# A change to a kernel

A Trainium2 kernel in Tile for eight cores. Each change is traced through the code before it is run; then its result is given, and at the end why.

## The inputs

From the reference program:

~~~python
kernel_name = 'mk_hybrid_d1_jaxref_r4_ee0142'
~~~

The reference program's inputs, by name, type and shape, before any split over the cores:

~~~text
L0_attn_a_batch: bfloat16 [2, 2048, 256]
L0_attn_a_W_qkv: bfloat16 [256, 768]
L0_attn_a_u_qkv: bfloat16 [768]
L0_attn_a_sigma_qkv: bfloat16 [1]
L0_attn_a_W_proj: bfloat16 [256, 256]
L0_attn_a_u_proj: bfloat16 [256]
L0_attn_a_sigma_proj: bfloat16 [1]
L0_attn_b_W1: bfloat16 [256, 256]
L0_attn_b_b1: bfloat16 [256]
L0_attn_b_W2: bfloat16 [16, 256]
L0_attn_b_b2: bfloat16 [16]
L0_attn_b_W3: bfloat16 [16, 256]
L0_attn_b_b3: bfloat16 [16]
L0_attn_b_A: bfloat16 [256, 16]
L0_ffn_gate_w: bfloat16 [8, 256]
L0_ffn_gate_b: bfloat16 [8]
L0_ffn_w1: bfloat16 [8, 256, 256]
L0_ffn_b1: bfloat16 [8, 256]
L0_ffn_w3: bfloat16 [8, 256, 256]
L0_ffn_b3: bfloat16 [8, 256]
L0_ffn_w2: bfloat16 [8, 256, 256]
L0_ffn_b2: bfloat16 [8, 256]
L0_ffn_ws1: bfloat16 [512, 256]
L0_ffn_bs1: bfloat16 [512]
L0_ffn_ws3: bfloat16 [512, 256]
L0_ffn_bs3: bfloat16 [512]
L0_ffn_ws2: bfloat16 [256, 512]
L0_ffn_bs2: bfloat16 [256]
~~~

## The kernel

This version passes the check below.

~~~python
from contextlib import ExitStack
import concourse.bass as bass
from concourse import mybir
from concourse.mybir import ActivationFunctionType as AF
from concourse.mybir import AluOpType as ALU
BF = mybir.dt.bfloat16
F32 = mybir.dt.float32
FH = mybir.dt.float16
PX = "L0_"
E = mybir.EngineType
def input_shard_spec():
    every = ("core_a", "core_b", "hbm")
    spec = {}
    for n in ("w1", "w2", "w3"):
        spec[PX + "ffn_" + n] = (every, None, None)
    for n in ("ffn_b1", "ffn_b3", "ffn_ws1", "ffn_ws3", "ffn_ws2", "attn_b_W1"):
        spec[PX + n] = (every, None)
    for n in ("ffn_bs1", "ffn_bs3", "attn_b_b1"):
        spec[PX + n] = (every,)
    return spec
def bcast(ap, axis, n):
    shape = list(ap.shape)
    new = ap.unsqueeze(axis)
    return new.to_broadcast(shape[:axis] + [n] + shape[axis:])
def kernel(tc, ins, outs):
    nc = tc.nc
    out = outs[0]
    I = {k[3:]: v for k, v in ins.items()}
    es = ExitStack()
    with es:
        const = es.enter_context(tc.sbuf_pool(name="const", bufs=1))
        wk = es.enter_context(tc.sbuf_pool(name="wk", bufs=2))
        pp = es.enter_context(tc.sbuf_pool(name="pp", bufs=4))
        psS = es.enter_context(tc.psum_pool(name="psS", bufs=3))
        psA = es.enter_context(tc.psum_pool(name="psA", bufs=1))
        psB = es.enter_context(tc.psum_pool(name="psB", bufs=3))
        psY = es.enter_context(tc.psum_pool(name="psY", bufs=1))
        creg = nc.sync.partition_id()
        x = I["attn_a_batch"]
        xk = const.tile([128, 4, 256], BF, name="xk")
        xo = const.tile([128, 4, 256], BF, name="xo")
        xkv = x.rearrange("b (h r p) d -> r h p b d", h=2, r=8)
        xov = x.rearrange("b (h i c) d -> c h i b d", h=2, c=8)
        wqkv = const.tile([128, 2, 768], BF, name="wqkv")
        nc.scalar.dma_start(out=wqkv[:], in_=I["attn_a_W_qkv"][:, :].rearrange("(k p) n -> p k n", p=128))
        uq = const.tile([128, 768], BF, name="uq")
        for h in range(2):
            nc.sync.dma_start(out=xk[:, 2 * h : 2 * h + 2, :], in_=xkv[bass.ds(creg, 1), h].rearrange("o p b d -> (o p) b d"))
            nc.sync.dma_start(out=xo[:, 2 * h : 2 * h + 2, :], in_=xov[bass.ds(creg, 1), h].rearrange("o i b d -> (o i) b d"))
        nat = const.tile([128, 6, 256], BF, name="nat")
        bc = const.tile([128, 6], BF, name="bc")
        n2 = const.tile([128, 2, 256], BF, name="n2")
        n2s = const.tile([32, 512], BF, name="n2s")
        b2a = const.tile([9, 256], BF, name="b2a")
        wproj = const.tile([128, 2, 256], BF, name="wproj")
        up = const.tile([128, 256], BF, name="up")
        sg = const.tile([128, 2], BF, name="sg")
        nc.vector.memset(bc[:], 0.0)
        nc.vector.memset(nat[:, 5, :], 0.0)
        idf = const.tile([128, 128], F32, name="idf")
        ident = const.tile([128, 128], BF, name="ident")
        hident = const.tile([128, 128], FH, name="hident")
        identh = const.tile([128, 128], FH, name="identh")
        hm = const.tile([128, 8], F32, name="hm")
        ones = const.tile([128, 128], F32, name="ones")
        mhalf = const.tile([128, 4], F32, name="mhalf")
        nc.vector.memset(ones[:], 1.0)
        nc.vector.memset(mhalf[:], -0.5)
        warm = const.tile([128, 4], F32, name="warm")
        nc.scalar.activation(out=warm[:], in_=mhalf[:], func=AF.Exp)
        with tc.manual_schedule(engines={E.Pool}):
            nc.gpsimd.memset(idf[:], 1.0)
            nc.gpsimd.affine_select(out=idf[:], in_=idf[:], pattern=[[1, 128]], compare_op=ALU.is_equal, fill=0.0, base=0, channel_multiplier=-1)
            for eng, dst, src in (
                (nc.gpsimd, nat[:, 0:2, :], I["ffn_w1"][0].rearrange("(m p) d -> p m d", p=128)),
                (nc.gpsimd, nat[:, 2:4, :], I["ffn_w3"][0].rearrange("(m p) d -> p m d", p=128)),
                (nc.gpsimd, n2[:], I["ffn_w2"][0].rearrange("(m p) d -> p m d", p=128)),
                (nc.gpsimd, nat[0:64, 4, :], I["ffn_ws1"][:, :]),
                (nc.gpsimd, nat[64:128, 4, :], I["ffn_ws3"][:, :]),
                (nc.scalar, n2s[:], I["ffn_ws2"][:, :]),
                (nc.scalar, nat[0:32, 5, :], I["attn_b_W1"][:, :]),
                (nc.scalar, uq[:], I["attn_a_u_qkv"][None, :].to_broadcast([128, 768])),
                (nc.scalar, sg[:, 0:1], I["attn_a_sigma_qkv"][None, :].to_broadcast([128, 1])),
                (nc.scalar, sg[:, 1:2], I["attn_a_sigma_proj"][None, :].to_broadcast([128, 1])),
                (nc.scalar, bc[:, 0:2], I["ffn_b1"][0].rearrange("(m p) -> p m", p=128)),
                (nc.scalar, bc[:, 2:4], I["ffn_b3"][0].rearrange("(m p) -> p m", p=128)),
                (nc.scalar, bc[0:64, 4:5], I["ffn_bs1"][:].rearrange("(p o) -> p o", o=1)),
                (nc.scalar, bc[64:128, 4:5], I["ffn_bs3"][:].rearrange("(p o) -> p o", o=1)),
                (nc.sync, nat[32:48, 5, :], I["attn_b_W2"][:, :]),
                (nc.sync, nat[48:64, 5, :], I["attn_b_W3"][:, :]),
                (nc.sync, nat[64:72, 5, :], I["ffn_gate_w"][:, :]),
                (nc.sync, bc[0:32, 5:6], I["attn_b_b1"][:].rearrange("(p o) -> p o", o=1)),
                (nc.sync, bc[32:48, 5:6], I["attn_b_b2"][:].rearrange("(p o) -> p o", o=1)),
                (nc.sync, bc[48:64, 5:6], I["attn_b_b3"][:].rearrange("(p o) -> p o", o=1)),
                (nc.sync, bc[64:72, 5:6], I["ffn_gate_b"][:].rearrange("(p o) -> p o", o=1)),
                (nc.sync, wproj[:], I["attn_a_W_proj"][:, :].rearrange("(k p) n -> p k n", p=128)),
                (nc.sync, up[:], I["attn_a_u_proj"][None, :].to_broadcast([128, 256])),
                (nc.sync, b2a[0:8, :], I["ffn_b2"][:, :]),
                (nc.sync, b2a[8:9, :], I["ffn_bs2"][None, :]),
            ):
                eng.dma_start(out=dst, in_=src)
        nc.vector.tensor_copy(ident[:], idf[:])
        nc.vector.tensor_copy(identh[:], idf[:])
        mk8 = const.tile([128, 8, 16], BF, name="mk8")
        mask = const.tile([128, 16], BF, name="mask")
        cg = nc.gpsimd.partition_id()
        def make_mask():
            nc.gpsimd.memset(hm[:], 1.0)
            nc.gpsimd.affine_select(out=hm[:], in_=hm[:], pattern=[[-16, 8]], compare_op=ALU.is_ge, fill=0.0, base=0, channel_multiplier=1)
            nc.gpsimd.affine_select(out=hm[:], in_=hm[:], pattern=[[16, 8]], compare_op=ALU.is_ge, fill=0.0, base=15, channel_multiplier=-1)
            nc.gpsimd.memset(mk8[:], 1.0)
            nc.gpsimd.affine_select(out=mk8[:], in_=mk8[:], pattern=[[1, 8], [8, 16]], compare_op=ALU.is_ge, fill=0.0, base=0, channel_multiplier=-1)
            nc.gpsimd.tensor_copy(mask[:], mk8[:, bass.ds(cg, 1), :].rearrange("p o i -> p (o i)"))
        def spectral_v(w, u, n):
            v = const.tile([128, 2], F32, name="spv%d" % n)
            vb = const.tile([128, 2], BF, name="spvb%d" % n)
            junk = wk.tile([128, 768], BF, name="spj", bufs=1)
            for k in range(2):
                nc.vector.tensor_tensor_reduce(out=junk[:, 0:n], in0=w[:, k, :], in1=u[:], scale=1.0, scalar=0.0, op0=ALU.mult, op1=ALU.add, accum_out=v[:, k : k + 1])
            nc.vector.tensor_copy(vb[:], v[:])
            return vb
        def spectral_s(w, vb, n):
            m = n // 128
            pw = psB.tile([128, 8], F32, name="pw", tag="b")
            for c in range(m):
                for k in range(2):
                    nc.tensor.matmul(pw[:, c : c + 1], lhsT=w[:, k, 128 * c : 128 * c + 128], rhs=vb[:, k : k + 1], start=(k == 0), stop=(k == 1))
            cols = const.tile([128, 2], F32, name="spc%d" % n)
            sq = wk.tile([128, 8], F32, name="spsq", bufs=1)
            sq2 = wk.tile([128, 2], F32, name="spsq2", bufs=1)
            wv = wk.tile([128, 8], F32, name="spwv", bufs=1)
            nc.vector.tensor_tensor_reduce(out=sq2[:], in0=vb[:], in1=vb[:], scale=1.0, scalar=0.0, op0=ALU.mult, op1=ALU.add, accum_out=cols[:, 1:2])
            nc.vector.tensor_copy(wv[:, 0:m], pw[:, 0:m])
            nc.vector.tensor_tensor_reduce(out=sq[:, 0:m], in0=wv[:, 0:m], in1=wv[:, 0:m], scale=1.0, scalar=0.0, op0=ALU.mult, op1=ALU.add, accum_out=cols[:, 0:1])
            pc = psB.tile([128, 2], F32, name="pc", tag="b")
            nc.tensor.matmul(pc[:], lhsT=ones[:], rhs=cols[:], start=True, stop=True)
            return pc
        def spectral_r(pc, n):
            tot = const.tile([128, 2], F32, name="spt%d" % n)
            nc.vector.tensor_copy(tot[:], pc[:])
            rr = const.tile([128, 1], F32, name="spr%d" % n)
            nc.vector.reciprocal(rr[:], tot[:, 0:1])
            nc.vector.tensor_mul(rr[:], rr[:], tot[:, 1:2])
            return rr
        sgf = const.tile([128, 2], F32, name="sgf")
        qs = const.tile([128, 1], F32, name="qs")
        def ln_stats(srcs, nt):
            mv = wk.tile([128, 4, 2], F32, name="mv", bufs=4)
            ve = wk.tile([128, 4], F32, name="ve", bufs=4)
            rs = wk.tile([128, 4], F32, name="rs", bufs=4)
            st = wk.tile([128, 4, 6], F32, name="st", bufs=4)
            for t in range(nt):
                nc.vector.bn_stats(out=st[:, t, :], in_=srcs[t])
            for t in range(nt):
                nc.vector.bn_aggr(out=mv[:, t, :], in_=st[:, t, :])
            nc.vector.tensor_scalar_add(ve[:, 0:nt], mv[:, 0:nt, 1], 1e-5)
            nc.gpsimd.tensor_tensor(out=rs[:, 0:nt], in0=ve[:, 0:nt], in1=mhalf[:, 0:nt], op=ALU.pow)
            return mv, rs
        def norm(dst, src, mv, rs, t):
            nc.vector.tensor_scalar(out=dst, in0=src, scalar1=mv[:, t, 0:1], scalar2=rs[:, t : t + 1], op0=ALU.subtract, op1=ALU.mult)
        def ln_norm(src, mv, rs):
            pt = psB.tile([128, 2, 2, 128], BF, name="pt", tag="b")
            for t in range(2):
                xn = wk.tile([128, 256], BF, name="xn", bufs=4)
                norm(xn[:], src[:, t, :], mv, rs, t)
                for k in range(2):
                    nc.tensor.transpose(pt[:, k, t, :], xn[:, 128 * k : 128 * k + 128], ident[:])
            return pt
        KVW = 528
        xkT = const.tile([128, 2, 256], BF, name="xkT")
        xoT = const.tile([128, 2, 256], BF, name="xoT")
        kvs = const.tile([128, 4, KVW], BF, name="kvs")
        kv0 = const.tile([128, 8, KVW], BF, name="kv0")
        kv1 = const.tile([128, 8, KVW], BF, name="kv1")
        kv23 = const.tile([128, 8, 2, KVW], BF, name="kv23")
        QB = const.tile([128, 2, 8, 512], BF, name="QB")
        qt = const.tile([128, 2, 256], BF, name="qt")
        nc.vector.memset(kvs[:, :, 256:KVW].rearrange("p t (h d) -> p t h d", d=17)[:, :, :, 16:17], 1.0)
        def tile_kv(b, kt):
            if kt >= 8:
                return kv23[:, kt - 8, b, :]
            return (kv0, kv1)[b][:, kt, :]
        def k_mm(h):
            pk = psB.tile([128, 2, 256], F32, name="pk", tag="b")
            for m in range(2):
                for k in range(2):
                    nc.tensor.matmul(pk[:, m, :], lhsT=wqkv[:, k, 256 + 128 * m : 384 + 128 * m], rhs=xkT[:, k, :], start=(k == 0), stop=(k == 1))
            nc.scalar.copy(kvs[:, 2 * h : 2 * h + 2, 0:256].rearrange("p t (m i) -> p t m i", m=2), pk[:].rearrange("p m (t i) -> p t m i", t=2))
        def v_mm(h):
            pv = psB.tile([128, 2, 256], F32, name="pv", tag="b")
            for t in range(2):
                for k in range(2):
                    c = 128 * t
                    nc.tensor.matmul(pv[:, t, :], lhsT=xkT[:, k, c : c + 128], rhs=wqkv[:, k, 512:768], start=(k == 0), stop=(k == 1))
            (nc.vector.tensor_copy if h else nc.scalar.copy)(kvs[:, 2 * h : 2 * h + 2, 256:KVW].rearrange("p t (h d) -> p t h d", d=17)[:, :, :, 0:16], pv[:].rearrange("p t (h d) -> p t h d", d=16))
        def q_mm(h):
            pq = psS.tile([128, 2, 256], F32, name="pq", tag="s")
            for m in range(2):
                for k in range(2):
                    nc.tensor.matmul(pq[:, m, :], lhsT=wqkv[:, k, 128 * m : 128 * m + 128], rhs=xoT[:, k, :], start=(k == 0), stop=(k == 1))
            nc.scalar.mul(qt[:], pq[:], qs[:])
        def q_mask(m, c0, c1):
            for h in range(8):
                if m == 0:
                    nc.vector.tensor_scalar_mul(QB[:, m, h, c0:c1], qt[:, m, :], hm[:, h : h + 1])
                else:
                    nc.scalar.mul(QB[:, m, h, c0:c1], qt[:, m, :], hm[:, h : h + 1])
        Pd = {}
        for mm in range(1, 8):
            for m in range(2):
                Pd[mm, m] = const.tile([128, 8, 128], BF, name="pd%d%d" % (mm, m))
                nc.vector.memset(Pd[mm, m][:, :, 0 : 16 * mm], 0.0)
        DEPTH = 2
        def attention(slots):
            pend = []
            pieces = []
            acc = {}
            def score(s, kt, m):
                b, h = s % 2, s // 2
                diag = kt >= 8 * h
                mm = kt - 8 * h if diag else 0
                lo = 16 * mm
                w = 128 - lo
                P = Pd[mm, m] if lo else pp.tile([128, 8, 128], BF, name="P")
                for hf in range(2):
                    S = psS.tile([128, 512], F32, name="S", tag="s")
                    nc.tensor.matmul(S[:, 0 : 4 * w], lhsT=tile_kv(b, kt)[:, 128 * m : 128 * m + 128], rhs=QB[:, m, 4 * hf : 4 * hf + 4, 128 * s + lo : 128 * s + 128], start=True, stop=True)
                    nc.scalar.activation(out=P[:, 4 * hf : 4 * hf + 4, lo:128], in_=S[:, 0 : 4 * w].rearrange("p (b i) -> p b i", b=4), func=AF.Exp)
                if diag:
                    nc.gpsimd.tensor_tensor(out=P[:, :, lo : lo + 16], in0=P[:, :, lo : lo + 16], in1=bcast(mask[:], 1, 8), op=ALU.mult)
                return P
            def pv(s, kt, m, P):
                if s not in acc:
                    acc[s] = psA.tile([128, 16, 18], F32, name="acc", tag="acc")
                    nc.vector.memset(acc[s][:], 0.0)
                for h in range(8):
                    nc.tensor.matmul(acc[s][:, 8 * m + h, 0:17], lhsT=P[:, h, :], rhs=tile_kv(s % 2, kt)[:, 256 + 17 * (8 * m + h) : 273 + 17 * (8 * m + h)], start=False, stop=(kt == 8 * (s // 2) + 7), skip_group_check=True)
                if kt == 8 * (s // 2) + 7 and m == 1:
                    pieces.extend(proj(s, acc[s]))
            def advance():
                if pend and len(pend) > DEPTH:
                    pv(*pend.pop(0))
                elif pieces:
                    pass
                if pieces:
                    pieces.pop(0)()
            for s in slots:
                for kt in range(8 * (s // 2) + 8):
                    for m in range(2):
                        pend.append((s, kt, m, score(s, kt, m)))
                        advance()
                        yield
            while pend:
                pv(*pend.pop(0))
                yield
            while pieces:
                pieces.pop(0)()
                yield
        cpr = const.tile([128, 1], F32, name="cpr")
        rqp = const.tile([128, 1], F32, name="rqp")
        NPK = 1984
        pk = const.tile([128, NPK], FH, name="pk")
        W = const.tile([128, 8, NPK], FH, name="W")
        Ws = const.tile([128, 4, 512], FH, name="Ws")
        loc = const.tile([128, 2, 40], FH, name="loc")
        cen = const.tile([128, 6, 256], FH, name="cen")
        def center(i):
            nc.vector.tensor_scalar(out=cen[:, i, 0:255], in0=nat[:, i, 0:255], scalar1=nat[:, i, 255:256], scalar2=None, op0=ALU.subtract)
        def prep_weights():
            pd = psB.tile([128, 2, 2, 128], BF, name="pdw", tag="b")
            for mi in range(2):
                for md in range(2):
                    nc.tensor.transpose(pd[:, mi, md, :], n2[:, md, 128 * mi : 128 * mi + 128], ident[:])
            nc.scalar.copy(pk[:, 1024:1536], pd[:].rearrange("p a b i -> p (a b i)"))
            pds = psB.tile([128, 4, 32], BF, name="pds", tag="b")
            for c in range(4):
                nc.tensor.transpose(pds[:, c, :], n2s[:, 128 * c : 128 * c + 128], ident[0:32, 0:32])
            nc.scalar.mul(pk[:, 1792:1920], pds[:].rearrange("p c o -> p (c o)"), 0.5)
            pt = psB.tile([128, 2, 4, 128], FH, name="ptw", tag="b")
            for i in range(4):
                for k in range(2):
                    nc.tensor.transpose(pt[:, k, i, :], cen[:, i, 128 * k : 128 * k + 128], identh[:])
            nc.scalar.copy(pk[:, 0:1024], pt[:].rearrange("p k i c -> p (k i c)"))
            pt2 = psB.tile([128, 2, 2, 128], FH, name="ptw2", tag="b")
            for i in range(2):
                for k in range(2):
                    nc.tensor.transpose(pt2[:, i, k, :], cen[:, 4 + i, 128 * k : 128 * k + 128], identh[:])
            nc.scalar.copy(pk[:, 1536:1792], pt2[:, 0].rearrange("p k c -> p (k c)"))
            nc.scalar.copy(pk[:, 1920:1984].rearrange("p (k c) -> p k c", k=2), pt2[:, 1, :, 0:32])
            nc.vector.tensor_copy(loc[:], pt2[:, 1, :, 32:72])
        def up_w(u, a, m, k):
            if u < 8:
                c = 512 * k + 256 * a + 128 * m
                return W[:, u, c : c + 128]
            c = 128 * (2 * (u - 8) + m)
            return Ws[:, 2 * k + a, c : c + 128]
        def down_w(u, m):
            if u < 8:
                return W[:, u, 1024 + 256 * m : 1280 + 256 * m]
            c = 1792 + 32 * (2 * (u - 8) + m)
            return W[:, :, c : c + 32]
        xf = const.tile([128, 4, 256], F32, name="xf")
        xa_bufs = []
        for i in range(4):
            t = const.tile([128, 256], FH, name="xa%d" % i)
            nc.vector.memset(t[:, 255:256], 1.0)
            xa_bufs.append(t)
        l_bufs, g_bufs = [], []
        for i in range(2):
            t = const.tile([128, 16], F32, name="lg%d" % i)
            nc.vector.memset(t[:], -3.0e38)
            l_bufs.append(t)
            t = const.tile([128, 16], FH, name="gg%d" % i)
            nc.vector.memset(t[:], 1.0)
            g_bufs.append(t)
        cnt = {"xa": 0, "g": 0}
        phase = {"attention": True}
        def ln_aug(xs):
            mv, rs = ln_stats([xs], 1)
            xa = xa_bufs[cnt["xa"] % 4]
            cnt["xa"] += 1
            norm(xa[:, 0:255], xs[:, 0:255], mv, rs, 0)
            for _ in range(3 if phase["attention"] else 5):
                yield False
            pt = psB.tile([128, 2, 128], FH, name="pta", tag="b")
            for k in range(2):
                nc.tensor.transpose(pt[:, k, :], xa[:, 128 * k : 128 * k + 128], identh[:])
            xT = wk.tile([128, 2, 128], FH, name="xT", bufs=3)
            nc.vector.tensor_copy(xT[:], pt[:])
            yield True
            return xT, mv, rs
        ready = {}
        def proj(s, acc):
            st = {}
            def normalise():
                rd = wk.tile([128, 16, 1], F32, name="rd")
                nc.vector.reciprocal(rd[:], acc[:, :, 16:17])
                st["A"] = wk.tile([128, 16, 16], BF, name="A")
                nc.vector.tensor_tensor(out=st["A"][:], in0=acc[:, :, 0:16], in1=rd[:].to_broadcast([128, 16, 16]), op=ALU.mult)
            def turn():
                Af = st["A"][:].rearrange("p h d -> p (h d)")
                pt = psB.tile([128, 2, 128], BF, name="ptA", tag="b")
                for k in range(2):
                    nc.tensor.transpose(pt[:, k, :], Af[:, 128 * k : 128 * k + 128], ident[:])
                st["AT"] = wk.tile([128, 2, 128], BF, name="AT")
                nc.vector.tensor_copy(st["AT"][:], pt[:])
            def project():
                po = psB.tile([128, 256], F32, name="po", tag="b")
                for k in range(2):
                    nc.tensor.matmul(po[:], lhsT=st["AT"][:, k, :], rhs=wproj[:, k, :], start=(k == 0), stop=(k == 1))
                nc.vector.scalar_tensor_tensor(out=xf[:, s, :], in0=po[:], scalar=cpr[:], in1=xo[:, s, :], op0=ALU.mult, op1=ALU.add)
                ready[s] = True
            return [normalise, turn, project]
        ybank = psY.tile([128, 2, 256], F32, name="ybank")
        def moe(s, dst):
            xs = xf[:, s, :]
            xT, _, _ = yield from ln_aug(xs)
            y = ybank[:, s % 2, :]
            nc.vector.memset(y, 0.0)
            pl = psB.tile([128, 8], F32, name="pl", tag="b")
            for k in range(2):
                nc.tensor.matmul(pl[:], lhsT=xT[:, k, :], rhs=loc[:, k, 32:40], start=(k == 0), stop=(k == 1))
            i = cnt["g"] % 2
            cnt["g"] += 1
            lg, gg = l_bufs[i], g_bufs[i]
            nc.vector.tensor_copy(lg[:, 0:8], pl[:])
            m8 = wk.tile([128, 8], F32, name="m8")
            nc.vector.max(out=m8[:], in_=lg[:, 0:8])
            ls = wk.tile([128, 8], F32, name="ls")
            nc.vector.tensor_scalar(out=ls[:], in0=lg[:, 0:8], scalar1=m8[:, 0:1], scalar2=None, op0=ALU.subtract)
            ee = wk.tile([128, 8], F32, name="ee")
            sm = wk.tile([128, 1], F32, name="sm")
            nc.scalar.activation(out=ee[:], in_=ls[:], func=AF.Exp, accum_out=sm[:])
            nc.vector.memset(m8[:, 2:8], -3.0e38)
            lr = wk.tile([128, 16], F32, name="lr")
            nc.vector.match_replace(out=lr[:], in_to_replace=m8[:], in_values=lg[:], imm_value=-3.2e38)
            sel = wk.tile([128, 8], F32, name="sel")
            nc.vector.tensor_tensor(out=sel[:], in0=lr[:, 0:8], in1=lg[:, 0:8], op=ALU.not_equal)
            rsm = wk.tile([128, 1], F32, name="rsm")
            nc.vector.reciprocal(rsm[:], sm[:])
            nc.vector.scalar_tensor_tensor(out=gg[:, 0:8], in0=ee[:], scalar=rsm[:], in1=sel[:], op0=ALU.mult, op1=ALU.mult)
            def up_unit(u):
                tail = not phase["attention"]
                pool, tag = (psS, "s") if tail and u % 2 else (psB, "b")
                ab = pool.tile([128, 2, 256], F32, name="ab", tag=tag)
                for a in range(2):
                    for m in range(2):
                        for k in range(2):
                            nc.tensor.matmul(ab[:, a, 128 * m : 128 * m + 128], lhsT=up_w(u, a, m, k), rhs=xT[:, k, :], start=(k == 0), stop=(k == 1))
                t = wk.tile([128, 256], FH, name="t", bufs=5)
                nc.scalar.activation(out=t[:], in_=ab[:, 0, :], func=AF.Tanh, scale=0.5)
                bsrc = ab[:, 1, :]
                if tail:
                    bt = wk.tile([128, 256], FH, name="bt", bufs=5)
                    nc.scalar.copy(bt[:], bsrc)
                    bsrc = bt[:]
                p1 = wk.tile([128, 256], FH, name="p1", bufs=5)
                nc.vector.scalar_tensor_tensor(out=p1[:], in0=t[:], scalar=1.0, in1=ab[:, 0, :], op0=ALU.add, op1=ALU.mult)
                p2 = wk.tile([128, 2, 128], FH, name="p2", bufs=6)
                nc.vector.tensor_tensor(out=p2[:].rearrange("p a b -> p (a b)"), in0=p1[:], in1=bsrc, op=ALU.mult)
                return p2
            def down(u, uu, last):
                for m in range(2):
                    nc.tensor.matmul(y, lhsT=uu[:, m, :], rhs=down_w(u, m), start=False, stop=last and m == 1, skip_group_check=True)
            G = wk.tile([128, 8, 128], FH, name="G")
            def gates(e4):
                pg = psB.tile([128, 4, 128], F32, name="pgb", tag="b")
                for e in range(4):
                    ee_ = 4 * e4 + e
                    nc.tensor.matmul(pg[:, e, :], lhsT=gg[:, ee_ : ee_ + 1].to_broadcast([128, 128]), rhs=hident[:], start=True, stop=True)
                nc.scalar.copy(G[:, 4 * e4 : 4 * e4 + 4, :], pg[:])
            pend = []
            held = []
            def emit(u):
                p2 = up_unit(u)
                if u >= 8:
                    pend.append((u, p2))
                else:
                    held.append((u, p2))
            def weigh():
                while held:
                    u, p2 = held.pop(0)
                    uu = wk.tile([128, 2, 128], FH, name="uu", bufs=5)
                    eng = nc.vector if u % 2 else nc.gpsimd
                    eng.tensor_tensor(out=uu[:], in0=p2[:], in1=bcast(G[:, u, :], 1, 2), op=ALU.mult)
                    pend.append((u, uu))
            def retire():
                u, uu = pend.pop(0)
                down(u, uu, u == 7)
            emit(8)
            yield True
            emit(9)
            yield True
            emit(0)
            yield True
            retire()
            emit(1)
            yield True
            gates(0)
            weigh()
            retire()
            yield True
            gates(1)
            pgt = psB.tile([16, 128], FH, name="pgt", tag="b")
            nc.tensor.transpose(pgt[:], gg[:], identh[:])
            gt = wk.tile([16, 128], FH, name="gt")
            nc.vector.tensor_copy(gt[:], pgt[:])
            emit(2)
            weigh()
            yield True
            emit(3)
            weigh()
            retire()
            yield True
            nc.tensor.matmul(y, lhsT=gt[0:9, :], rhs=b2a[:], start=False, stop=False, skip_group_check=True)
            for u in range(4, 8):
                emit(u)
                weigh()
                retire()
                yield True
            while pend:
                retire()
                yield True
            nc.vector.tensor_tensor(out=dst, in0=xs, in1=y, op=ALU.add)
        def ssm(s):
            xs = xf[:, s, :]
            xT, mv, rs = yield from ln_aug(xs)
            xn = wk.tile([128, 256], F32, name="xnf")
            norm(xn[:], xs, mv, rs, 0)
            pz = psB.tile([128, 288], F32, name="pz", tag="b")
            for k in range(2):
                nc.tensor.matmul(pz[:, 0:256], lhsT=xT[:, k, :], rhs=W[:, :, 1920 + 32 * k : 1952 + 32 * k], start=(k == 0), stop=(k == 1))
            for k in range(2):
                nc.tensor.matmul(pz[:, 256:288], lhsT=xT[:, k, :], rhs=loc[:, k, 0:32], start=(k == 0), stop=(k == 1))
            sp = wk.tile([128, 256], F32, name="sp")
            nc.scalar.activation(out=sp[:], in_=pz[:, 0:256], func=AF.Softplus)
            bs = wk.tile([128, 32], F32, name="bs")
            nc.vector.tensor_copy(bs[:], pz[:, 256:288])
            bj = wk.tile([128, 16], F32, name="bj")
            bcs = wk.tile([128, 1], F32, name="bcs")
            nc.vector.tensor_tensor_reduce(out=bj[:], in0=bs[:, 0:16], in1=bs[:, 16:32], scale=1.0, scalar=0.0, op0=ALU.mult, op1=ALU.add, accum_out=bcs[:])
            nc.vector.scalar_tensor_tensor(out=xn[:], in0=xn[:], scalar=bcs[:], in1=sp[:], op0=ALU.mult, op1=ALU.mult)
            nc.vector.tensor_add(xs, xs, xn[:])
            for _ in range(3 if phase["attention"] else 5):
                yield False
        xsend = const.tile([128, 4, 256], BF, name="xsend")
        every = [const.tile([128, 8, 256], BF, name="every%d" % s) for s in range(4)]
        outv = out[:, :, :].rearrange("b (s i j) d -> s b i j d", j=8, i=128)
        with tc.collective(replica_groups=[list(range(8))], shared_outs=[kv0[:], kv1[:], kv23[:], W[:]] + [e[:] for e in every], sems=8) as cc:
            def share(dst, src, i, pattern="R p c -> S p R c"):
                cc.remote_dma_broadcast_einops(dst, src, remote_sem=cc.sems[i], repeat=pattern)
                cc.wait_inc(cc.sems[i], 16, acquire=[dst])
            with tc.manual_schedule(engines={E.PE, E.DVE, E.Pool, E.Activation}):
                mvk, rsk = ln_stats([xk[:, t, :] for t in range(2)], 2)
                mvo, rso = ln_stats([xo[:, t, :] for t in range(2)], 2)
                ptk = ln_norm(xk[:, 0:2, :], mvk, rsk)
                nc.scalar.copy(xkT[:], ptk[:].rearrange("p k t i -> p k (t i)"))
                pto = ln_norm(xo[:, 0:2, :], mvo, rso)
                nc.scalar.copy(xoT[:], pto[:].rearrange("p k t i -> p k (t i)"))
                make_mask()
                k_mm(0)
                v_mm(0)
                vq = spectral_v(wqkv, uq, 768)
                pcq = spectral_s(wqkv, vq, 768)
                nc.vector.tensor_copy(sgf[:], sg[:])
                rq = spectral_r(pcq, 768)
                nc.vector.scalar_tensor_tensor(out=qs[:], in0=sgf[:, 0:1], scalar=0.25, in1=sgf[:, 0:1], op0=ALU.mult, op1=ALU.mult)
                nc.vector.tensor_mul(qs[:], qs[:], rq[:])
                q_mm(0)
                for m in range(2):
                    q_mask(m, 0, 256)
            share(kv0[:], kvs[:, 0, :], 4)
            share(kv1[:], kvs[:, 1, :], 5)
            tc.no_sync_barrier()
            for i in range(6):
                center(i)
            nc.vector.tensor_copy(cen[:, :, 255:256], bc[:].unsqueeze(2))
            prep_weights()
            share(W[:], pk[:], 7)
            accs = {}
            def spectral_proj():
                vp = spectral_v(wproj, up, 256)
                rp = spectral_r(spectral_s(wproj, vp, 256), 256)
                nc.vector.tensor_mul(rqp[:], rq[:], rp[:])
                nc.gpsimd.tensor_tensor(out=rqp[:], in0=rqp[:], in1=mhalf[:, 0:1], op=ALU.pow)
                nc.vector.reciprocal(rqp[:], rqp[:])
                nc.vector.tensor_mul(cpr[:], sgf[:, 0:1], sgf[:, 1:2])
                nc.vector.tensor_mul(cpr[:], cpr[:], rqp[:])
            def post(s):
                yield from moe(s, xf[:, s, :])
                yield from ssm(s)
                yield from moe(s, xsend[:, s, :])
                share(every[s][:], xsend[:, s, :], s)
                nc.sync.dma_start(out=outv[s // 2, s % 2], in_=every[s][:])
                yield
            def side():
                spectral_proj()
                nc.vector.tensor_scalar_mul(hident[:], idf[:], 0.5)
                mv1, rs1 = ln_stats([xk[:, 2 + t, :] for t in range(2)], 2)
                yield
                yield
                pt1 = ln_norm(xk[:, 2:4, :], mv1, rs1)
                nc.scalar.copy(xkT[:], pt1[:].rearrange("p k t i -> p k (t i)"))
                yield
                k_mm(1)
                yield
                v_mm(1)
                share(kv23[:], kvs[:, 2:4, :], 6, "R p t c -> S p R t c")
                mv2, rs2 = ln_stats([xo[:, 2 + t, :] for t in range(2)], 2)
                yield
                yield
                pt2 = ln_norm(xo[:, 2:4, :], mv2, rs2)
                nc.vector.tensor_copy(xoT[:], pt2[:].rearrange("p k t i -> p k (t i)"))
                yield
                q_mm(1)
                yield
                for m in range(2):
                    q_mask(m, 256, 512)
                    yield
            def unpack():
                nc.vector.tensor_copy(Ws[:].rearrange("p x (r c) -> p x r c", c=64), W[:, :, 1536:1792].rearrange("p r (x c) -> p x r c", c=64))
            unpack()
            with tc.manual_schedule(engines={E.PE}):
                A = attention(range(4))
                sd = side()
                waiting = [0, 1, 2, 3]
                active = []
                def steps(all_of_them):
                    while waiting and waiting[0] in ready and len(active) < 2:
                        active.append(post(waiting.pop(0)))
                    for g in list(active):
                        r = next(g, None)
                        if r is None:
                            active.remove(g)
                        if r and not all_of_them:
                            break
                for _ in A:
                    if sd is not None:
                        sd = None if next(sd, sd) is sd else sd
                    steps(False)
                phase["attention"] = False
                while active or waiting:
                    steps(True)
~~~

## The check

Each version is built for the chip and then run in the instruction-level simulator with its race detector on. The run must end, and the outputs must be finite and agree with the reference within bounds. A version can fail by a data race, a semaphore race, a deadlock, NaN or inf, wrong values, a read of memory that it has not written, or a refusal by the build. The simulator fills memory that was never written with NaN and refuses most reads of bytes that still belong to an earlier tile. Tile gives a tile its slot at its first write; tiles of one tag take their slots in the order in which the code first writes them, while other ready work may be reordered; a deadlock over slots is found when the kernel is built. The race detector takes semaphore waits and drains, with what follows from them, as order. Queue order serves between TensorE's matmuls and transposes, except in the row-tile case below; on another engine it does not order a compute instruction's write after an earlier compute instruction's read, whatever the distance. It also counts as data races, when nothing orders them, two engines on one PSUM bank and 32-partition quadrant, reads included; two matmuls from different row tiles of one tiling mode into one bank and quadrant; and two Pool instructions in which different Q7 cores both read or both write the same 16 partitions, the cores being counted from each operand's start partition. A wait on an engine's compute instruction covers its earlier compute instructions. Most reads of SBUF or PSUM bytes last written under another tensor's name are refused, padding included.

## Change 1, to the kernel above

~~~diff
--- before.py
+++ after.py
@@ -105,6 +105,8 @@
         mask = const.tile([128, 16], BF, name="mask")
         cg = nc.gpsimd.partition_id()
         def make_mask():
+            nc.gpsimd.iota(c8[:], pattern=[[1, 8]], base=0, channel_multiplier=0, allow_small_or_imprecise_dtypes=True)
+            nc.gpsimd.tensor_copy(cvec[:], c8[:, bass.ds(cg, 1)])
             nc.gpsimd.memset(hm[:], 1.0)
             nc.gpsimd.affine_select(out=hm[:], in_=hm[:], pattern=[[-16, 8]], compare_op=ALU.is_ge, fill=0.0, base=0, channel_multiplier=1)
             nc.gpsimd.affine_select(out=hm[:], in_=hm[:], pattern=[[16, 8]], compare_op=ALU.is_ge, fill=0.0, base=15, channel_multiplier=-1)
@@ -161,7 +163,7 @@
         def ln_norm(src, mv, rs):
             pt = psB.tile([128, 2, 2, 128], BF, name="pt", tag="b")
             for t in range(2):
-                xn = wk.tile([128, 256], BF, name="xn", bufs=4)
+                xn = wk.tile([128, 256], BF, name="xn", bufs=2)
                 norm(xn[:], src[:, t, :], mv, rs, t)
                 for k in range(2):
                     nc.tensor.transpose(pt[:, k, t, :], xn[:, 128 * k : 128 * k + 128], ident[:])
@@ -256,6 +258,102 @@
             while pieces:
                 pieces.pop(0)()
                 yield
+        LIMIT = 70.0
+        unsafe = const.tile([128, 1], mybir.dt.int32, name="unsafe")
+        qmax = const.tile([8, 2, 2], F32, name="qmax")
+        wn8 = const.tile([8, 2], F32, name="wn8")
+        Aslow = const.tile([128, 4, 256], BF, name="Aslow")
+        hmb = const.tile([128, 8], BF, name="hmb")
+        onesb = const.tile([128, 1], BF, name="onesb")
+        cvec = const.tile([128, 1], F32, name="cvec")
+        c8 = const.tile([128, 8], F32, name="c8")
+        def guard_weights():
+            nc.vector.tensor_copy(hmb[:], hm[:])
+            nc.vector.memset(onesb[:], 1.0)
+            sq = wk.tile([128, 768], BF, name="spj", bufs=1)[:, 0:512].rearrange("p (a c) -> p a c", a=2)
+            nc.gpsimd.tensor_tensor(out=sq, in0=wqkv[:, :, 256:512], in1=wqkv[:, :, 256:512], op=ALU.mult)
+            yield
+            pn = psB.tile([128, 2], F32, name="pn", tag="b")
+            for m in range(2):
+                for k in range(2):
+                    nc.tensor.matmul(pn[:, m : m + 1], lhsT=sq[:, k, 128 * m : 128 * m + 128], rhs=onesb[:], start=(k == 0), stop=(k == 1))
+            wn = wk.tile([128, 2], F32, name="gwn", bufs=1)
+            nc.vector.tensor_copy(wn[:], pn[:])
+            yield
+            p8 = psB.tile([8, 2], F32, name="p8", tag="b")
+            nc.tensor.matmul(p8[:], lhsT=hm[:], rhs=wn[:], start=True, stop=True)
+            nc.vector.tensor_copy(wn8[:], p8[:])
+        def guard_queries(h):
+            sq = wk.tile([128, 768], BF, name="spj", bufs=1)[:, 0:512].rearrange("p (a c) -> p a c", a=2)
+            nc.gpsimd.tensor_tensor(out=sq, in0=qt[:], in1=qt[:], op=ALU.mult)
+            yield
+            yield
+            pq2 = psB.tile([8, 2, 256], F32, name="pq2", tag="b")
+            for m in range(2):
+                nc.tensor.matmul(pq2[:, m, :], lhsT=hmb[:], rhs=sq[:, m, :], start=True, stop=True)
+            nc.vector.reduce_max(out=qmax[:, h, :], in_=pq2[:], axis=mybir.AxisListType.X)
+        def guard_flag():
+            b2 = wk.tile([8, 2, 2], F32, name="gb2", bufs=1)
+            nc.vector.tensor_tensor(out=b2[:], in0=qmax[:], in1=bcast(wn8[:], 1, 2), op=ALU.mult)
+            over = wk.tile([8, 2, 2], F32, name="gov", bufs=1)
+            nc.vector.tensor_scalar(out=over[:], in0=b2[:], scalar1=256.0, scalar2=LIMIT * LIMIT if LIMIT > 0 else -1.0, op0=ALU.mult, op1=ALU.is_gt)
+            cnt8 = wk.tile([8, 1], F32, name="gcn", bufs=1)
+            nc.vector.reduce_max(out=cnt8[:], in_=over[:].rearrange("p a b -> p (a b)"), axis=mybir.AxisListType.X)
+            yield
+            pf = psB.tile([128, 1], F32, name="pf", tag="b")
+            nc.tensor.matmul(pf[:], lhsT=ones[0:8, :], rhs=cnt8[:], start=True, stop=True)
+            nc.vector.tensor_copy(unsafe[:], pf[:])
+        def slow_attention():
+            CM = xk[:].rearrange("p (a b) d -> p a (b d)", a=2)
+            for ch in range(2):
+                io = wk.tile([128, 512], F32, name="slow", bufs=1)
+                nc.gpsimd.iota(io[:], pattern=[[1, 512]], base=512 * ch, channel_multiplier=-8, allow_small_or_imprecise_dtypes=True)
+                nc.vector.tensor_scalar(out=CM[:, ch, :], in0=io[:], scalar1=cvec[:], scalar2=-3.0e38, op0=ALU.is_gt, op1=ALU.mult)
+            for s in range(4):
+                b, h = s % 2, s // 2
+                chunks = [((kv0, kv1)[b][:], ch, h == 0) for ch in range(2)]
+                if h:
+                    chunks += [(kv23[:, :, b, :], ch, True) for ch in range(2)]
+                n = len(chunks)
+                for m in range(2):
+                    with tc.For_i(0, 8) as h8:
+                        mx = wk.tile([128, 4], F32, name="smx", bufs=1)
+                        den = wk.tile([128, 4], F32, name="sden", bufs=1)
+                        one = wk.tile([128, 4], F32, name="sone", bufs=1)
+                        def logits(kvt, ch, diag):
+                            S = psB.tile([128, 4, 128], F32, name="Sq", tag="b")
+                            nc.tensor.matmul(S[:], lhsT=QB[:, m, bass.ds(h8, 1), 128 * s : 128 * s + 128].rearrange("p o i -> p (o i)"), rhs=kvt[:, 4 * ch : 4 * ch + 4, 128 * m : 128 * m + 128], start=True, stop=True)
+                            Sf = S[:].rearrange("p r k -> p (r k)")
+                            if not diag:
+                                return Sf
+                            t = wk.tile([128, 512], F32, name="slow", bufs=1)
+                            nc.vector.tensor_tensor(out=t[:], in0=Sf, in1=CM[:, ch, :], op=ALU.add)
+                            return t[:]
+                        for i, c in enumerate(chunks):
+                            nc.vector.reduce_max(out=mx[:, i : i + 1], in_=logits(*c), axis=mybir.AxisListType.X)
+                        nc.vector.reduce_max(out=one[:, 0:1], in_=mx[:, 0:n], axis=mybir.AxisListType.X)
+                        nc.vector.tensor_scalar_mul(one[:, 1:2], one[:, 0:1], -1.0)
+                        accs_ = psB.tile([128, 512], F32, name="aslow", tag="b")
+                        for i, (kvt, ch, diag) in enumerate(chunks):
+                            L = logits(kvt, ch, diag)
+                            Pq = uq[:, 0:512]
+                            nc.scalar.activation(out=Pq, in_=L, func=AF.Exp, bias=one[:, 1:2], accum_out=den[:, i : i + 1])
+                            pt = psB.tile([128, 4, 128], BF, name="spt", tag="b")
+                            for r in range(4):
+                                nc.tensor.transpose(pt[:, r, :], Pq[:, 128 * r : 128 * r + 128], ident[:])
+                            PT = n2[:].rearrange("p a (b i) -> p (a b) i", b=2)
+                            nc.scalar.copy(PT, pt[:])
+                            for r in range(4):
+                                nc.tensor.matmul(
+                                    accs_[:, 0:16],
+                                    lhsT=PT[:, r, :],
+                                    rhs=kvt[:, 4 * ch + r, bass.ds(h8 * 17 + (256 + 136 * m), 16)],
+                                    start=(i == 0 and r == 0),
+                                    stop=(i == n - 1 and r == 3),
+                                )
+                        nc.vector.reduce_sum(out=one[:, 2:3], in_=den[:, 0:n], axis=mybir.AxisListType.X)
+                        nc.vector.reciprocal(one[:, 3:4], one[:, 2:3])
+                        nc.vector.tensor_scalar_mul(Aslow[:, s, bass.ds(h8 * 16 + 128 * m, 16)], accs_[:, 0:16], one[:, 3:4])
         cpr = const.tile([128, 1], F32, name="cpr")
         rqp = const.tile([128, 1], F32, name="rqp")
         NPK = 1984
@@ -330,6 +428,7 @@
             yield True
             return xT, mv, rs
         ready = {}
+        selected = {}
         def proj(s, acc):
             st = {}
             def normalise():
@@ -337,6 +436,7 @@
                 nc.vector.reciprocal(rd[:], acc[:, :, 16:17])
                 st["A"] = wk.tile([128, 16, 16], BF, name="A")
                 nc.vector.tensor_tensor(out=st["A"][:], in0=acc[:, :, 0:16], in1=rd[:].to_broadcast([128, 16, 16]), op=ALU.mult)
+                nc.vector.copy_predicated(st["A"][:].rearrange("p h d -> p (h d)"), unsafe[:].to_broadcast([128, 256]), Aslow[:, s, :])
             def turn():
                 Af = st["A"][:].rearrange("p h d -> p (h d)")
                 pt = psB.tile([128, 2, 128], BF, name="ptA", tag="b")
@@ -387,14 +487,14 @@
                     for m in range(2):
                         for k in range(2):
                             nc.tensor.matmul(ab[:, a, 128 * m : 128 * m + 128], lhsT=up_w(u, a, m, k), rhs=xT[:, k, :], start=(k == 0), stop=(k == 1))
-                t = wk.tile([128, 256], FH, name="t", bufs=5)
+                t = wk.tile([128, 256], FH, name="t", bufs=4)
                 nc.scalar.activation(out=t[:], in_=ab[:, 0, :], func=AF.Tanh, scale=0.5)
                 bsrc = ab[:, 1, :]
                 if tail:
-                    bt = wk.tile([128, 256], FH, name="bt", bufs=5)
+                    bt = wk.tile([128, 256], FH, name="bt", bufs=3)
                     nc.scalar.copy(bt[:], bsrc)
                     bsrc = bt[:]
-                p1 = wk.tile([128, 256], FH, name="p1", bufs=5)
+                p1 = wk.tile([128, 256], FH, name="p1", bufs=4)
                 nc.vector.scalar_tensor_tensor(out=p1[:], in0=t[:], scalar=1.0, in1=ab[:, 0, :], op0=ALU.add, op1=ALU.mult)
                 p2 = wk.tile([128, 2, 128], FH, name="p2", bufs=6)
                 nc.vector.tensor_tensor(out=p2[:].rearrange("p a b -> p (a b)"), in0=p1[:], in1=bsrc, op=ALU.mult)
@@ -420,7 +520,7 @@
             def weigh():
                 while held:
                     u, p2 = held.pop(0)
-                    uu = wk.tile([128, 2, 128], FH, name="uu", bufs=5)
+                    uu = wk.tile([128, 2, 128], FH, name="uu", bufs=4)
                     eng = nc.vector if u % 2 else nc.gpsimd
                     eng.tensor_tensor(out=uu[:], in0=p2[:], in1=bcast(G[:, u, :], 1, 2), op=ALU.mult)
                     pend.append((u, uu))
@@ -534,6 +634,10 @@
                 nc.sync.dma_start(out=outv[s // 2, s % 2], in_=every[s][:])
                 yield
             def side():
+                nc.vector.memset(Aslow[:], 0.0)
+                yield from guard_weights()
+                yield from guard_queries(0)
+                yield
                 spectral_proj()
                 nc.vector.tensor_scalar_mul(hident[:], idf[:], 0.5)
                 mv1, rs1 = ln_stats([xk[:, 2 + t, :] for t in range(2)], 2)
@@ -556,7 +660,14 @@
                 yield
                 for m in range(2):
                     q_mask(m, 256, 512)
-                    yield
+                yield from guard_queries(1)
+                yield
+                yield from guard_flag()
+                yield
+                flag = nc.values_load(unsafe[0:1, 0:1], min_val=0, max_val=1)
+                with tc.If(flag > 0):
+                    slow_attention()
+                yield
             def unpack():
                 nc.vector.tensor_copy(Ws[:].rearrange("p x (r c) -> p x r c", c=64), W[:, :, 1536:1792].rearrange("p r (x c) -> p x r c", c=64))
             unpack()
~~~

### Trace

1. The hunks, in the diff's order.
 - `make_mask`: adds an iota into `c8` and a copy of one column into `cvec`, both on Pool.
 - `ln_norm`: tag `xn` goes from 4 slots to 2.
 - New block: constants `unsafe` (int32), `qmax`, `wn8`, `Aslow`, `hmb`, `onesb`, `cvec`, `c8`; generators `guard_weights`, `guard_queries`, `guard_flag`; function `slow_attention`. Tags `spj`, `slow`, several small ones, and psB tag `b`.
 - `selected = {}`: new, used by no printed line.
 - `normalise`: adds `copy_predicated` reading `unsafe` and `Aslow[:, s, :]`.
 - `up_unit` and `weigh`: `t`, `p1` and `uu` from 5 to 4, `bt` from 5 to 3.
 - `side`: memset of `Aslow` and guard stages in front; the per-mask yield goes; query guard, flag and a conditional slow path at the end.

2. `make_mask`. Do the names exist when used? `c8` and `cvec` are assigned after the definition of `make_mask`, but it is called later, inside the collective block, so the closure finds both. The iota and the copy start at partition 0 and cover 128 partitions, so each Q7 core reads only partitions that it wrote. `cvec` is written before `slow_attention` could read it. This closes.

3. Space, in bytes per partition, with small tiles padded to 32.
 - Constants declared through `mask`: 18112. Spectral constants, `sgf` and `qs`: 384. `xkT` and `xoT`: 2048. `kvs`: 4224. `kv0`, `kv1`, `kv23`: 33792. `QB`: 16384. `qt`: 1024. `Pd`: 14 x 2048 = 28672. Running: 104640.
 - `cpr`, `rqp`: 64. `pk`: 3968. `W`: 31744. `Ws`: 4096. `loc`: 160. `cen`: 3072. `xf`: 4096. `xa`: 2048. Gate buffers: 192. `xsend`: 2048. `every`: 16384. Running: 172512.
 - `pp`: 8192, giving 180704. New constants: 2048 + 7 x 32 = 2272.
 - `wk` after the cuts: 29824, with `slow` 2048 and `spj` 1536 in it.
 - Total 212800. The Trainium skill's SBUF page gives 224 KiB less 16 KiB of descriptor scratch, about 208 KiB usable, or 212992. It fits, narrowly.

4. Slot cuts. `ln_norm` makes two `xn` tiles per call; each is transposed before the call ends in program order, so two slots suffice. A `weigh` after `gates(0)` drains `held` with units 0 and 1; `pend` then holds few `uu` tiles, and `retire` frees them. During units 4 to 7 each pass adds one and retires one. At `emit(2); weigh(); yield; emit(3); weigh(); retire()`, the queue holds unit 9 or later entries and up to four `uu`: before it, `retire` has popped 8 and 9, leaving 0 and 1; then 2 and 3 are added, making four, and 0 is retired. Afterwards unit 4 makes four again, which matches `bufs=4`. With two active generators, another `moe` may also hold `uu` tiles, so a wait there stays possible but is not shown certain.

5. Operands of the guards. `sq` is Pool, SBUF to SBUF. `pn` accumulates two separate columns in turn, each finished before the next starts. `p8` takes F32 operands with K=128, M=8. `pq2` is [8, 2, 256] F32, 2048 bytes, one bank. `pf` has K=8 and writes [128, 1]. `spj` has one slot; `guard_queries(0)` ends its matmul reads in side call 5, before `spectral_v` asks for the slot in call 6. `qmax[:, 0]` and `qmax[:, 1]` are both written before `b2`. These close.

6. `slow_attention`. `accs_`, one `Sq` and one `spt` take the three slots of tag `b`; each `Sq` is read before the next `spt` is finished with. It runs only if the flag is positive.

7. The moved reads: who writes `unsafe` before `copy_predicated` reads it? The only writer is `nc.vector.tensor_copy(unsafe[:], pf[:])` at the end of `guard_flag`; there is no memset of it. `Aslow` does have one, in side call 1.

8. Attention by hand. The driver runs attention step n, then side call n. Slot 0 has 8 x 2 = 16 scores, so step n appends item n. With `DEPTH = 2`, step 3 is the first with three pending and pops item 1; step n pops item n-2. Step 18 pops item 16, which is (s=0, kt=7, m=1). That `pv` extends `pieces`, and the next lines of the same `advance`, `if pieces: pieces.pop(0)()`, run `normalise` for slot 0. So the read of `unsafe` is emitted in attention step 18.

9. Side by hand, counting yields.
 - `guard_weights` 2, `guard_queries(0)` 2, the plain yield 1: five.
 - After `spectral_proj` two yields: seven. After `pt1`: eight. After `k_mm(1)`: nine. After `v_mm(1)` two: eleven. After `pt2`: twelve. After `q_mm(1)`: thirteen.
 - Both `q_mask` calls now yield nothing; `guard_queries(1)` two: fifteen. Plain yield: sixteen. `guard_flag` inner yield: seventeen.
 - The copy into `unsafe` therefore falls in side call 18, and the flag load in call 19.

10. Does call 18 precede step 18? `for _ in A:` advances attention first, and only its body calls `next(sd, sd)`. Step 18 is thus traced before call 18, by one step. Tile takes dependencies from traced order, so the read in slot 0 cannot be tied to a later write; at most that write is held after the read. No other line fills these four bytes under the name `unsafe`.

11. What would the read see? Memory never written, which the simulator fills with NaN. Taken as an int32 mask it is nonzero, so even if admitted, it would choose the zeros of `Aslow` for slot 0. Slot 1 finishes at step 34, after the flag, so only slot 0 is affected. The removed `q_mask` yield does no harm: slot 2 starts at step 33, after call 14.

12. Weighing. Space closes narrowly, slot counts leave only a possible wait, and the guard operands close. The read of `unsafe` in `normalise` for slot 0, emitted before its only write, is certain from program order on every core. The expected first failure is a read of never-written memory; wrong values in slot 0 would be the consequence if that read were admitted.

Verdict before the run: it reads memory that it has not written, or goes out of bounds (chance of passing: 4 in 100).

### Result

The version read memory that it had not written, or went out of bounds.

~~~text
concourse.bass_interp.WorkerFailure: Worker process crashed during simulation: 2 (exit code 1)
Worker 2 raised RuntimeError: Attempt to read data for sbuf tensor unsafe_222 (id: 52) accessed memory that's uninitialized
~~~

## Trying a fix

Step 10 found it: Worker 2's `unsafe_222` is the `unsafe` that slot 0's `normalise` reads before `guard_flag` writes it. The selection must follow the conditional `slow_attention()`, while `acc` must still be evacuated on time, so only `copy_predicated` moves, into a `turn` held by `selected`.

~~~diff
--- before.py
+++ after.py
@@ -245,5 +245,5 @@
                 elif pieces:
                     pass
-                if pieces:
+                if pieces and (selected or len(pieces) == 3):
                     pieces.pop(0)()
             for s in slots:
@@ -437,7 +437,7 @@
                 st["A"] = wk.tile([128, 16, 16], BF, name="A")
                 nc.vector.tensor_tensor(out=st["A"][:], in0=acc[:, :, 0:16], in1=rd[:].to_broadcast([128, 16, 16]), op=ALU.mult)
-                nc.vector.copy_predicated(st["A"][:].rearrange("p h d -> p (h d)"), unsafe[:].to_broadcast([128, 256]), Aslow[:, s, :])
             def turn():
                 Af = st["A"][:].rearrange("p h d -> p (h d)")
+                nc.vector.copy_predicated(Af, unsafe[:].to_broadcast([128, 256]), Aslow[:, s, :])
                 pt = psB.tile([128, 2, 128], BF, name="ptA", tag="b")
                 for k in range(2):
@@ -668,4 +668,5 @@
                 with tc.If(flag > 0):
                     slow_attention()
+                selected[0] = True
                 yield
             def unpack():
~~~

Slot 0 still reads `acc` in step 18, before `acc[1]` needs the single psA slot. `selected` is set in side call 19, so `turn` comes in step 20 and `project` in step 21, after both writers. Space is unchanged. `post(0)` starts one step later. A fault around the conditional, hidden by the early stop, remains the main risk. Chance of passing: 74 in 100.

The patched version passed the check.

The run confirms that slot 0 reads the flag after its write. It does not show whether any core took the slow path, and the patched version was not run on a chip. The patch cures the fault, and slot 0's `turn`, `project` and `post(0)` are traced one step later. Another place to mend is `max_val=1`: `pf` sums eight rows of 0 or 1, so the flag can reach 8.

## Why change 1 failed

Dependencies follow traced order: a read traced before the only write cannot wait for it. Before the change, `normalise` read only `acc` and `rd`, both written earlier in its own chain, so the pace of `side` did not matter to it.

A chip would be harmed too, by the code: slot 0 would select between its fast result and the zeros of `Aslow` by stale bytes, and a needed slow result would not yet exist (not run).

The trace in hindsight. Steps 8 to 10 decided it, and their counts hold on a recount. The space sum recounts to 212800 bytes against about 208 KiB.

Step 4 is false in "the queue holds unit 9 or later entries": at `emit(2)` unit 9 is already retired and `pend` holds 0 and 1, as the same step then says; its maximum of four `uu` is right.

The pass of the patched version, which keeps the slot cuts and new constants, shows for the build and simulator that the possible wait of step 4 is no deadlock and that the narrow sum of step 3 fits. Step 11's value of the mask is a guess about a read that was refused.

To carry over. When a change adds a read to a stage driven by one generator and the write to a stage of another, count the yields of both to the step where each is emitted, and see which the driver advances first.
